# A change to a kernel

A Trainium2 kernel in raw Bass. Each change is traced through the code before it is run; then its result is given, and at the end why.

## The inputs

The reference program's inputs, by name, type and shape:

~~~text
x: float32 [6250, 64]
src: int32 [206250]
dst: int32 [206250]
edge_attr_48: float32 [206250, 48]
edge_type_3: int32 [206250]
L0_gnn_u: float32 [1, 16]
L0_gnn_W1: float32 [112, 256]
L0_gnn_b1: float32 [256]
L0_gnn_W2: float32 [256, 64]
L0_gnn_b2: float32 [64]
L1_gnn_W: float32 [128, 64]
L1_gnn_b: float32 [64]
L2_gnn_W_att: float32 [64, 512]
L2_gnn_att_src: float32 [8, 64]
L2_gnn_att_dst: float32 [8, 64]
L2_gnn_bias_att: float32 [64]
L2_gnn_W1: float32 [64, 128]
L2_gnn_b1: float32 [128]
L2_gnn_W2: float32 [128, 64]
L2_gnn_b2: float32 [64]
L2_gnn_ln1_g: float32 [64]
L2_gnn_ln1_b: float32 [64]
L2_gnn_ln2_g: float32 [64]
L2_gnn_ln2_b: float32 [64]
L3_gnn_W_rel: float32 [3, 64, 64]
L3_gnn_W_self: float32 [64, 64]
L3_gnn_b_self: float32 [64]
~~~

## The kernel

This version passes the check below. Parts that the changes do not touch are left out, as marked.

~~~python
import concourse.bass as bass
from concourse import mybir
from contextlib import ExitStack
f32, i32, bf16 = mybir.dt.float32, mybir.dt.int32, mybir.dt.bfloat16
ALU = mybir.AluOpType
ACT = mybir.ActivationFunctionType
X = mybir.AxisListType.X
P = 128
D = 64
FE = 48
# ... lines 11 to 17 stand in the diff
BIG = 1e30
LN_EPS = 1e-5
def rows_of(n):
    a = n // 16 * 16
    return [(0, a), (a, n)] if a < n else [(0, n)]
class Chain:
    def __init__(self, nc, ctx, name, loops=0):
        self.sem = {k: ctx.enter_context(nc.semaphore(f"{name}_{k}")) for k in ("c", "hw", "sw")}
        self.pace = ctx.enter_context(nc.semaphore(f"{name}_pace"))
        self.loops, self.steps, self.prev = loops, [], None
    def end(self):
        kind = self.steps[-1][2]
        total = sum(1 if k == "c" else 16 * n for _, _, k, n in self.steps if k == kind)
        return self.sem[kind], total * self.loops + 1 if self.loops else total
    def add(self, engine, fn, kind="c", n=1):
        self.steps.append((engine, fn, kind, n))
    def run(self, engine, eng):
        total = {"c": 0, "hw": 0, "sw": 0}
        for _, _, kind, n in self.steps:
            total[kind] += 1 if kind == "c" else 16 * n
        if not any(s[0] == engine for s in self.steps):
            return
        if self.steps[0][0] == engine and self.prev:
            eng.wait_ge(*self.prev.end())
        if self.loops:
            assert self.steps[-1][2] == "c"
            if self.steps[0][0] == engine:
                eng.sem_inc(self.sem["c"], 1)
# ... lines 46 to 51 left out
    def _body(self, engine, eng, i, total, credit):
        count = {"c": credit, "hw": 0, "sw": 0}
        before = "c"
        for e, fn, kind, n in self.steps:
            if e == engine and (count[before] or credit):
                eng.wait_ge(self.sem[before], i * total[before] + count[before])
                if self.loops and engine == "tensor":
                    eng.sem_inc(self.pace, 1)
            if e == engine:
                done = fn(eng, i)
                for d in done if isinstance(done, list) else [done]:
                    d.then_inc(self.sem[kind], 1 if kind == "c" else 16)
            count[kind] += 1 if kind == "c" else 16 * n
            before = kind
def build(nc, x, src, dst, edge_attr, edge_type, w0a, b0a, w0b, b0b, w1, b1, watt, att_s, att_d, batt, wf1, bf1, wf2,
          bf2, g1, be1, g2, be2, w3, b3, out):
    N, E = x.shape[0], src.shape[0]
    T = -(-E // (P * 2 * HALF)) * 2 * HALF
    EP = P * T
    J = -(-(N + 1) // (P * JB)) * JB
    NP = P * J
    HI = NP // P
# ... lines 74 to 83 left out
    h1_d = dram("h1_table", [NP, D])
    as_d = dram("att_src_table", [NP, HEADS])
    hw_d = dram("att_feature_table", [NP, HD])
    y3_d = dram("relation_table", [3 * NP, D])
    run_d = dram("running_sums", [EP, D])
# ... lines 89 to 95 left out
    def per_edge(t):
        return t[0:EP, :].rearrange("(p t) f -> p t f", t=T)
    top = ExitStack()
    with top:
        def sb(name, shape, dt=f32, ctx=top):
            return ctx.enter_context(nc.sbuf_tensor(name, shape, dt))
        def sem(name):
            return top.enter_context(nc.semaphore(name))
        ps = [top.enter_context(nc.psum_tensor(f"bank{b}", [P, 512], f32)) for b in range(8)]
# ... lines 105 to 108 left out
        src_i = sb("src_i", [P, T], i32)
        same = sb("same_dst", [P, T])
        ident = sb("ident", [P, P])
# ... lines 112 to 118 left out
        run = [sb(f"run{h}", [P, HALF, D]) for h in range(2)]
        idx = [sb(f"idx{h}", [P, HALF], i32) for h in range(2)]
        mask = [sb(f"mask{h}", [P, HALF]) for h in range(2)]
        def bc(ap, shape):
            return ap.to_broadcast(shape)
        def normalise(ch, dst_t, src_t, tmp, relu=True, gain=None, shift=None):
# ... lines 125 to 128 left out
            ch.add(V, lambda e, i: e.tensor_scalar(st[:, :], st[:, :], 1.0 / D, None, ALU.mult))
            ch.add(V, lambda e, i: e.tensor_tensor(dst_t[:, :, :], src_t[:, :, :], bc(s3, full), ALU.subtract))
            ch.add(V, lambda e, i: e.tensor_tensor(tmp[:, :, :], dst_t[:, :, :], dst_t[:, :, :], ALU.mult))
            ch.add(V, lambda e, i: e.tensor_reduce(st2[:, :], tmp[:, :, :], X, ALU.add))
            ch.add(V, lambda e, i: e.tensor_scalar(st2[:, :], st2[:, :], 1.0 / D, LN_EPS, ALU.mult, ALU.add))
            ch.add("scalar", lambda e, i: e.activation(st2[:, :], st2[:, :], ACT.Sqrt))
            ch.add(V, lambda e, i: e.reciprocal(st2[:, :], st2[:, :]))
            ch.add(V, lambda e, i: e.tensor_tensor(dst_t[:, :, :], dst_t[:, :, :], bc(q3, full), ALU.mult))
            if relu:
                ch.add(V, lambda e, i: e.tensor_scalar(dst_t[:, :, :], dst_t[:, :, :], 0.0, None, ALU.max))
            if gain is not None:
                ch.add(V, lambda e, i: e.tensor_tensor(dst_t[:, :, :], dst_t[:, :, :],
                                                       bc(gain[:, :].unsqueeze(1), full), ALU.mult))
                ch.add(V, lambda e, i: e.tensor_tensor(dst_t[:, :, :], dst_t[:, :, :],
                                                       bc(shift[:, :].unsqueeze(1), full), ALU.add))
        def stage(*chains):
            for a, b in zip(chains, chains[1:]):
                b.prev = a
            with nc.Block() as block:
                for name in ("sync", "gpsimd", "scalar", "vector", "tensor"):
                    def body(e, name=name):
                        for ch in chains:
                            ch.run(name, e)
                    getter = {"sync": block.sync, "gpsimd": block.gpsimd, "scalar": block.scalar,
                              "vector": block.vector, "tensor": block.tensor}[name]
                    getter(body)
# ... lines 155 to 162 stand in the diff
        iota = sb("iota_row", [P, P], f32, l0)
        lower = sb("strict_lower", [P, P], f32, l0)
        upper = sb("strict_upper", [P, P], f32, l0)
        dumprow = sb("dump_row", [P, 1], f32, l0)
        ones = sb("ones", [P, 1], f32, l0)
        zero = sb("zero", [P, 1024], f32, l0)
        c0 = ExitStack()
        dst_i = sb("dst_i", [P, T], i32, c0)
        dtmp = sb("dst_tmp", [P, T], i32, c0)
        edge_d = sb("edge_of_runs", [P, 3], i32, c0)
# ... lines 173 to 175 left out
        def load_runs(e, tile, flat):
            body = flat[0:(P - 1) * T].rearrange("(p t) -> p t", t=T)
            d = [e.dma_start(tile[a:b, :], body[a:b, :]) for a, b in rows_of(P - 1)]
            return d + [e.dma_start(tile[P - 1:P, 0:TAILE], flat[(P - 1) * T:E].unsqueeze(0))]
        def node_rows(e, tile, flat, back=False):
            body = flat[0:PN * J, :].rearrange("(p j) f -> p j f", j=J)
            pairs = [(tile[a:b, :, :], body[a:b, :, :]) for a, b in rows_of(PN)]
            pairs.append((tile[PN:PN + 1, 0:TAILN, :], flat[PN * J:N, :].unsqueeze(0)))
            return [e.dma_start(b, a) if back else e.dma_start(a, b) for a, b in pairs]
        ch = chain("setup")
        def clear(e, i):
            e.memset(xs[:, :, :], 0.0)
            e.memset(src_i[:, :], 0)
            e.memset(dst_i[:, :], N)
            e.memset(src0[:, :], N)
# ... lines 191 to 229 left out
        def constants(e, i):
            e.iota(iota[:, :], [[1, P]], base=0, channel_multiplier=0, allow_small_or_imprecise_dtypes=True)
            e.iota(dumprow[:, :], [[0, 1]], base=DUMP, channel_multiplier=1, allow_small_or_imprecise_dtypes=True)
            e.iota(link[:, :, :], [[1, J], [J, P]], base=0, channel_multiplier=0, allow_small_or_imprecise_dtypes=True)
            e.affine_select(out=ident[:, :], in_=ident[:, :], compare_op=ALU.not_equal, fill=1.0, base=0,
                            pattern=[[-1, P]], channel_multiplier=1)
            e.affine_select(out=lower[:, :], in_=lower[:, :], compare_op=ALU.is_gt, fill=0.0, base=0,
# ... lines 237 to 241 left out
        def same_a(e, i):
            e.tensor_tensor(same[:, 1:T], dst_i[:, 1:T], dst_i[:, 0:T - 1], ALU.is_equal)
            e.tensor_tensor(same[:, 0:1], dst_i[:, 0:1], prev_d[:, :], ALU.is_equal)
            e.tensor_copy(edge_f[:, :], edge_d[:, :])
            e.tensor_copy(first_i[:, :], dst_i[:, 0:1])
            e.tensor_copy(last_f[:, :], dst_i[:, T - 1:T])
            e.tensor_copy(src0f[:, :], src0[:, :])
# ... lines 249 to 253 left out
        ch.add(V, lambda e, i: e.tensor_tensor(prevf[:, :], edge_f[:, 1:2], edge_f[:, 2:3], ALU.is_equal))
        ch.add(V, lambda e, i: e.scalar_tensor_tensor(linkf[:, :], edge_f[:, 1:2], 1.0, prevf[:, :], ALU.add,
                                                      ALU.mult))
        ch.add(V, lambda e, i: e.tensor_scalar(linkf[:, :], linkf[:, :], -1.0, None, ALU.add))
# ... lines 258 to 274 stand in the diff
                                         "hist_added", "dup", "targets", "val_free", "pace"))
            s_add = [sem(f"l0_acc{k}") for k in range(NACC)]
            s_init, s_tail = sem("l0_init"), sem("l0_tail")
            LOOPS = T // (2 * HALF)
            attr_v = edge_attr[0:P * TF, :].rearrange("(p t) f -> p t f", t=TF)
            with nc.Block() as block:
                @block.sync
# ... lines 282 to 288 stand in the diff
                            e.wait_ge(s_tail, 16)
                            e.dma_start(attr[h][0:REST, HALF - 1, :], edge_attr[P * TF:E, :]).then_inc(s_tail, 16)
                            e.wait_ge(s_tail, 32)
                            e.dma_start(attr[h][:, 0:HALF - 1, :], attr_v[:, t0:TF, :]).then_inc(s_attr[h], 16)
                        else:
                            e.dma_start(attr[h][:, :, :], attr_v[:, bass.ds(t0, HALF), :]).then_inc(s_attr[h], 16)
                    if LOOPS > 1:
                        with e.Fori(0, LOOPS - 1) as i:
                            load(i, 0)
                            load(i, 1)
                    load(LOOPS - 1, 0)
# ... lines 300 to 402 stand in the diff
                    e.sem_inc(s_vfree, 1)
                    e.sem_inc(s_tgt, 2)
                    for k in range(NACC):
                        e.dma_start(acc_d[k][0:1, :], zero[0:1, 0:D]).then_inc(s_add[k], 16)
                    with e.Fori(0, LOOPS) as i:
# ... lines 408 to 414 stand in the diff
                                e.sem_inc(s_acc, 1)
                                e.indirect_dma_start(acc_d[k], bass.IndirectOffsetOnAxis(ap=idx[h][:, r:r + 1], axis=0),
                                                     val[h][:, r, :], None, compute_op=ALU.add).then_inc(s_add[k], 16)
                                if r == NACC - 1:
                                    e.sem_inc(s_vfree, 1)
                    for k in range(NACC):
                        e.wait_ge(s_add[k], 16 * (LOOPS * (2 * HALF // NACC) + 1))
        with ExitStack() as ctx:
            cum = sb("cum", [P, P], f32, ctx)
            before = sb("before", [P, 1], f32, ctx)
# ... lines 425 to 429 left out
            both = sb("both", [P, J, D + FE], f32, ctx)
            bothj = sb("both_step", [P, JB, D + FE], f32, ctx)
            ct = sb("both_t", [D + FE, JB * P], f32, ctx)
            ht = sb("hidden_t", [P, 2, JB * P], f32, ctx)
            w0a_s = sb("w0a", [D + FE, 256], f32, ctx)
# ... lines 435 to 492 left out
            lp.add("scalar", untranspose(ct, D + FE))
            def up0(e, i):
                for c in range(2):
                    for b, (lo, hi) in enumerate(((0, 512), (512, JB * P))):
                        last = e.matmul(ps[2 + 2 * c + b][:, 0:hi - lo], w0a_s[:, c * P:(c + 1) * P], ct[:, lo:hi],
# ... lines 498 to 500 left out
            def relu0(e, i):
                for c in range(2):
                    for b, (lo, hi) in enumerate(((0, 512), (512, JB * P))):
                        last = e.activation(ht[:, c, lo:hi], ps[2 + 2 * c + b][:, 0:hi - lo], ACT.Relu,
# ... lines 505 to 507 left out
            def down0(e, i):
                for j in range(JB):
                    for c in range(2):
                        last = e.matmul(ps[6][:, j * D:(j + 1) * D], ht[:, c, j * P:(j + 1) * P], w0b_s[:, c, :],
# ... lines 512 to 514 left out
            def tiles(bank, n=JB, w=D):
                return ps[bank][:, 0:n * w].rearrange("p (j f) -> p j f", f=w)
            lp.add(V, lambda e, i: e.tensor_tensor(xs[:, bass.ds(i * JB, JB), :], xs[:, bass.ds(i * JB, JB), :],
                                                   tiles(6), ALU.add))
            ch2 = chain("norm1")
            normalise(ch2, hs, xs, part)
# ... lines 521 to 594 stand in the diff
                        e.dma_start(per_edge(run_d)[:, h:h + 1, :], hs[:, 0:1, :]).then_inc(s_st[h], 16)
                    for h in range(2):
                        e.wait_ge(s_st[h], 16)
                    with e.Fori(0, LP) as i:
# ... lines 599 to 605 stand in the diff
        def collect(ch, res, table, tail, w):
            ch.add("gpsimd", lambda e, i: [
                e.indirect_dma_start(res[:, j, :], None, table,
                                     bass.IndirectOffsetOnAxis(ap=last_i[:, j:j + 1], axis=0)) for j in range(J)],
                   "sw", J)
            ch.add("vector", lambda e, i: e.tensor_tensor(res[:, :, :], res[:, :, :],
                                                          bc(nonempty[:, :].unsqueeze(2), [P, J, w]), ALU.mult))
            per = 512 // w
            def carry(e, i):
                for j in range(J):
                    last = e.matmul(ps[j // per][:, (j % per) * w:(j % per + 1) * w], link[:, j, :], tail,
                                    start=True, stop=True)
                return last
            ch.add("tensor", carry)
            def fold(e, i):
                for b in range(-(-J // per)):
                    n = min(per, J - b * per)
                    last = e.tensor_tensor(res[:, b * per:b * per + n, :], res[:, b * per:b * per + n, :],
                                           ps[b][:, 0:n * w].rearrange("p (j f) -> p j f", f=w), ALU.add)
                return last
# ... lines 626 to 632 stand in the diff
            neigh = sb("neigh", [P, J, D], f32, ctx)
            pair = sb("pair", [P, JB, 2 * D], f32, ctx)
            pt = sb("pair_t", [P, JB * P], f32, ctx)
            w1_s = sb("w1", [P, D], f32, ctx)
# ... lines 637 to 641 left out
            collect(ch, neigh, run_d, run[1][:, HALF - 1, :], D)
            ch.add(V, lambda e, i: e.tensor_tensor(neigh[:, :, :], neigh[:, :, :],
                                                   bc(rdeg[:, :].unsqueeze(2), [P, J, D]), ALU.mult))
            lp = chain("dense1", J // JB)
            def join(e, i):
                e.tensor_copy(pair[:, :, 0:D], hs[:, bass.ds(i * JB, JB), :])
                return e.tensor_copy(pair[:, :, D:2 * D], neigh[:, bass.ds(i * JB, JB), :])
# ... lines 649 to 651 left out
            def dense1(e, i):
                for j in range(JB):
                    last = e.matmul(ps[2][:, j * D:(j + 1) * D], pt[:, j * P:(j + 1) * P], w1_s[:, :],
# ... lines 655 to 657 left out
            lp.add(V, lambda e, i: e.tensor_tensor(tmp7[:, :, :], tiles(2), bc(b1_s[:, :].unsqueeze(1), [P, JB, D]),
# ... lines 659 to 708 left out
        alpha = sb("alpha", [P, T, HEADS], f32, att)
        selfw = sb("self_weight", [P, J, HEADS], f32, att)
        with ExitStack() as ctx:
            rows8 = [sb(f"logit_rows{h}", [P, HALF, HEADS], f32, ctx) for h in range(2)]
            s_g = [sem(f"l2a_rows{h}") for h in range(2)]
            s_idx, s_use, s_pace = sem("l2a_staged"), sem("l2a_used"), sem("l2a_pace")
            LP = T // (2 * HALF)
            with nc.Block() as block:
                @block.scalar
                def _(e):
                    with e.Fori(0, LP) as i:
                        for h in range(2):
                            hh = i * 2 + h
                            e.wait_ge(s_use, hh + 1)
                            e.copy(idx[h][:, :], src_i[:, bass.ds(hh * HALF, HALF)]).then_inc(s_idx, 1)
                @block.gpsimd
                def _(e):
                    with e.Fori(0, LP) as i:
                        for h in range(2):
                            hh = i * 2 + h
                            e.wait_ge(s_idx, hh + 1)
                            e.sem_inc(s_pace, 1)
                            for r in range(HALF):
                                e.indirect_dma_start(rows8[h][:, r, :], None, as_d,
                                                     bass.IndirectOffsetOnAxis(ap=idx[h][:, r:r + 1], axis=0))\
                                 .then_inc(s_g[h], 16)
                @block.vector
                def _(e):
                    e.sem_inc(s_use, 2)
                    with e.Fori(0, LP) as i:
                        for h in range(2):
                            e.wait_ge(s_g[h], (i + 1) * 16 * HALF)
                            e.tensor_copy(alpha[:, bass.ds((i * 2 + h) * HALF, HALF), :], rows8[h][:, :, :])\
                             .then_inc(s_use, 1)
        with ExitStack() as ctx:
# ... lines 744 to 824 left out
            for k in range(NCH):
                o, b = rc[k % 2], rc[(k + 1) % 2]
                sx.add("sync", lambda e, i, k=k: e.dma_start(tab[:, :, :], per_edge(spread_d)[:, chunk(k), :]), "hw")
                sx.add(V, scans(same[:, chunk(k)], lambda a: tab[:, :, a], lambda a: tab[:, :, a],
                                lambda a: tabl[:, a:a + 1], ALU.mult, ALU.add, 2 * HEADS))
                sx.add(V, lambda e, i: e.tensor_copy(tabl[:, :], tab[:, TC - 1, :]))
                al = alpha[:, chunk(k), :]
                sx.add(V, lambda e, i, al=al: e.tensor_tensor(al, al, tab[:, :, 0:HEADS], ALU.add))
                sx.add(V, leaky(al, al))
                sx.add(V, lambda e, i, al=al: e.tensor_tensor(al, al, tab[:, :, HEADS:16], ALU.subtract))
                sx.add("scalar", lambda e, i, al=al: e.activation(al, al, ACT.Exp))
                init = (lambda a, b=b: b[:, TC - 1, a:a + 1]) if k else (lambda a: 0.0)
                sx.add(V, scans(same[:, chunk(k)], lambda a, k=k: alpha[:, chunk(k), a], lambda a, o=o: o[:, :, a],
                                init, ALU.mult, ALU.add))
                sx.add("sync", lambda e, i, k=k, o=o: e.dma_start(per_edge(run8_d)[:, chunk(k), :], o[:, :, :]), "hw")
            collect(sx, mx, run8_d, rc[(NCH - 1) % 2][:, TC - 1, :], HEADS)
# ... lines 841 to 843 left out
            sx.add(V, lambda e, i: e.tensor_scalar(am[:, :, 0:HEADS], mx[:, :, :], 1.0 / HEADS, None, ALU.mult))
            sx.add(V, lambda e, i: e.tensor_tensor(selfw[:, :, :], selfw[:, :, :], am[:, :, 0:HEADS], ALU.mult))
# ... lines 846 to 848 left out
            for k in range(NCH):
                sx.add("sync", lambda e, i, k=k: e.dma_start(tab[:, :, :], per_edge(spread_d)[:, chunk(k), :]), "hw")
                sx.add(V, scans(same[:, chunk(k)], lambda a: tab[:, :, a], lambda a: tab[:, :, a],
                                lambda a: tabl[:, a:a + 1], ALU.mult, ALU.add))
                sx.add(V, lambda e, i: e.tensor_copy(tabl[:, 0:HEADS], tab[:, TC - 1, 0:HEADS]))
                al = alpha[:, chunk(k), :]
# ... lines 855 to 862 stand in the diff
            vecs = {n: sb(f"row_{n}", [P, D], f32, ctx) for n in ("batt", "g1", "be1", "g2", "be2", "bf2")}
            wf1_s = sb("wf1", [D, 2 * D], f32, ctx)
            bf1_s = sb("bf1", [P, 1], f32, ctx)
            wf2_s = sb("wf2", [2 * D, D], f32, ctx)
            feat = sb("self_features", [P, JB, HD], f32, ctx)
# ... lines 868 to 870 left out
            t7 = sb("x1_step_t", [D, JB * P], f32, ctx)
            hid = sb("hidden2_t", [P, JB * P], f32, ctx)
            ch = chain("nodes2")
            rowsrc = {"batt": batt, "g1": g1, "be1": be1, "g2": g2, "be2": be2, "bf2": bf2}
# ... lines 875 to 881 stand in the diff
            lp.add(V, lambda e, i: e.tensor_tensor(
                feat[:, :, :].rearrange("p j (a f) -> p (j a) f", f=D),
                feat[:, :, :].rearrange("p j (a f) -> p (j a) f", f=D),
                bc(sw7[:, :, :].rearrange("p j a -> p (j a)").unsqueeze(2), [P, JB * HEADS, D]), ALU.mult))
            lp.add(V, lambda e, i: e.tensor_reduce(self7[:, :, :],
                                                   feat[:, :, :].rearrange("p j (a f) -> p j f a", f=D), X, ALU.add))
            lp.add(V, lambda e, i: e.tensor_tensor(res[:, bass.ds(i * JB, JB), :], res[:, bass.ds(i * JB, JB), :],
# ... lines 889 to 891 left out
            ch2.add(V, lambda e, i: e.tensor_tensor(res[:, :, :], res[:, :, :], hs[:, :, :], ALU.add))
            ch2.add(V, lambda e, i: e.tensor_tensor(res[:, :, :], res[:, :, :],
                                                    bc(vecs["batt"][:, :].unsqueeze(1), full), ALU.add))
            normalise(ch2, x1, res, hs, relu=False, gain=vecs["g1"], shift=vecs["be1"])
            lp2 = chain("ffn", J // JB)
            lp2.add(V, lambda e, i: e.tensor_copy(step7[:, :, :], x1[:, bass.ds(i * JB, JB), :]))
            lp2.add("tensor", transposes(step7, D))
            lp2.add("scalar", untranspose(t7, D))
            def up2(e, i):
                e.matmul(ps[2][:, :], wf1_s[:, :], t7[:, 0:512], start=True, stop=True)
                return e.matmul(ps[3][:, 0:JB * P - 512], wf1_s[:, :], t7[:, 512:JB * P], start=True, stop=True)
            lp2.add("tensor", up2)
            def relu2(e, i):
                e.activation(hid[:, 0:512], ps[2][:, :], ACT.Relu, bias=bf1_s[:, 0:1])
                return e.activation(hid[:, 512:JB * P], ps[3][:, 0:JB * P - 512], ACT.Relu, bias=bf1_s[:, 0:1])
# ... lines 907 to 924 left out
        idx3 = sb("relation_index", [P, T], i32)
        with ExitStack() as ctx:
# ... lines 927 to 941 left out
            lp.add(V, lambda e, i: e.tensor_copy(step7[:, :, :], hs[:, bass.ds(i * JB, JB), :]))
            lp.add("tensor", transposes(step7, D))
            lp.add("scalar", untranspose(t7, D))
            def relate(e, i):
                for j in range(JB):
                    last = e.matmul(ps[2 + j // 2][:, (j % 2) * 256:(j % 2 + 1) * 256], t7[:, j * P:(j + 1) * P],
# ... lines 948 to 950 left out
            def evac3(e, i):
                for j in range(JB):
                    o = ps[2 + j // 2][:, (j % 2) * 256:(j % 2) * 256 + 192].rearrange("p (r f) -> p r f", f=D)
                    last = e.copy(rel[:, :, j, :], o)
                return last
            lp.add("scalar", evac3)
            lp.add("sync", lambda e, i: [
                e.dma_start(per_node(y3_d[r * NP:(r + 1) * NP, :])[:, bass.ds(i * JB, JB), :], rel[:, r, :, :])
                for r in range(3)], "hw", 3)
            def keep(e, i):
                for b in range(4):
                    n = min(2, JB - 2 * b)
                    v = ps[2 + b][:, 0:n * 256].rearrange("p (j f) -> p j f", f=256)[:, :, 192:256]
                    last = e.tensor_tensor(own[:, bass.ds(i * JB + 2 * b, n), :], v,
                                           bc(b3_s[:, :].unsqueeze(1), [P, n, D]), ALU.add)
                return last
            lp.add(V, keep)
# ... lines 968 to 974 stand in the diff
            collect(ch, res, run_d, run[1][:, HALF - 1, :], D)
            ch.add(V, lambda e, i: e.tensor_tensor(res[:, :, :], res[:, :, :], own[:, :, :], ALU.add))
            ch.add(V, lambda e, i: e.scalar_tensor_tensor(res[:, :, :], res[:, :, :], 0.0, xs[:, :, :], ALU.max,
                                                          ALU.add))
            ch.add("sync", lambda e, i: node_rows(e, res, out, back=True), "hw", len(rows_of(PN)) + 1)
            stage(ch)
def kernel(**inputs):
# ... lines 982 to 987 left out
    given = {
        "x": g["x"], "src": g["src"], "dst": g["dst"], "edge_attr": g["edge_attr_48"], "edge_type": g["edge_type_3"],
        "w0a": g["L0_gnn_W1"], "b0a": g["L0_gnn_b1"].reshape(2, 128).T, "w0b": g["L0_gnn_W2"], "b0b": g["L0_gnn_b2"],
# ... lines 991 to 995 left out
        "w3": _np.concatenate([w_rel[0].T, w_rel[1].T, w_rel[2].T, g["L3_gnn_W_self"].T], axis=1),
# ... lines 997 to 1007 left out
~~~

## The check

Each version is built for the chip and then run in the instruction-level simulator with its race detector on. The run must end, and the outputs must be finite and agree with the reference within bounds. A version can fail by a data race, a semaphore race, a deadlock, NaN or inf, wrong values, a read of memory that it has not written, or a refusal by the build. The simulator fills memory that was never written with NaN and refuses most reads of bytes that still belong to an earlier tile. The race detector takes semaphore waits and drains, with what follows from them, as order. Queue order serves between TensorE's matmuls and transposes, except in the row-tile case below; on another engine it does not order a compute instruction's write after an earlier compute instruction's read, whatever the distance. It also counts as data races, when nothing orders them, two engines on one PSUM bank and 32-partition quadrant, reads included; two matmuls from different row tiles of one tiling mode into one bank and quadrant; and two Pool instructions in which different Q7 cores both read or both write the same 16 partitions, the cores being counted from each operand's start partition. A wait on an engine's compute instruction covers its earlier compute instructions. Most reads of SBUF or PSUM bytes last written under another tensor's name are refused, padding included.

## Change 1, to the kernel above

~~~diff
--- before.py
+++ after.py
@@ -11,7 +11,6 @@
 HEADS = 8
 HD = HEADS * D
 HALF = 26
-BHALF = 13
 NACC = 4
 JB = 7
 NCH = 4
@@ -155,8 +154,8 @@
         def chain(name, loops=0):
             return Chain(nc, top, name, loops)
         l0 = ExitStack()
-        src0 = sb("src0", [P, T], i32, l0)
-        src0f = sb("src0f", [P, T], f32, l0)
+        src0 = sb("src0", [P, T + HALF], i32, l0)
+        src0f = sb("src0f", [P, T + HALF], f32, l0)
         dlo = sb("dst_lo", [P, T], f32, l0)
         dhi = sb("dst_hi", [P, T], f32, l0)
         hist = sb("hist", [P, P], f32, l0)
@@ -258,17 +257,19 @@
         ch.add(V, lambda e, i: e.tensor_scalar(link[:, :, :], link[:, :, :], linkf[:, 0:1], None, ALU.is_equal))
         stage(ch)
         c0.close()
+        GROUPS = [(r, min(r + 4, HALF)) for r in range(0, HALF, 4)]
+        NG = len(GROUPS)
+        assert NG % 2
         with ExitStack() as ctx:
             attr = [sb(f"attr{h}", [P, HALF, FE], f32, ctx) for h in range(2)]
             val = [sb(f"val{h}", [P, HALF, D], f32, ctx) for h in range(2)]
-            eq = [sb(f"eq{k}", [P, P], f32, ctx) for k in range(4)]
+            eq = [sb(f"eq{k}", [P, 4, P], f32, ctx) for k in range(2)]
             sfs = [sb(f"src_tile{h}", [P, HALF], f32, ctx) for h in range(2)]
             dups = [sb(f"dups{h}", [P, HALF], f32, ctx) for h in range(2)]
-            scr = [sb(f"scratch{k}", [P, P], f32, ctx) for k in range(4)]
+            scr = [sb(f"scratch{k}", [P, P], f32, ctx) for k in range(8)]
             tgt = sb("target_f", [P, HALF], f32, ctx)
             ohlo = [sb(f"onehot_lo{h}", [P, HALF, P], bf16, ctx) for h in range(2)]
             ohhi = [sb(f"onehot_hi{h}", [P, HALF, HI], bf16, ctx) for h in range(2)]
-            HB = HALF // 2
             s_attr = [sem(f"l0_attr{h}") for h in range(2)]
             s_stage, s_psrc, s_eq, s_sum, s_val, s_hot, s_hist, s_hadd, s_dup, s_tgt, s_vfree, s_acc = (
                 sem(f"l0_{n}") for n in ("staged", "src_rows", "equal", "summed", "values", "onehots", "hist",
@@ -282,7 +283,7 @@
                 def _(e):
                     e.wait_ge(s_init, 1)
                     def load(i, h, last=False):
-                        e.wait_ge(s_sum, (i * 2 + h + 1) * HB + 1)
+                        e.wait_ge(s_sum, (i * 2 + h + 1) * NG + 1)
                         t0 = (i * 2 + h) * HALF
                         if last:
                             e.dma_start(attr[h][:, HALF - 1, :], zero[:, 0:FE]).then_inc(s_tail, 16)
@@ -300,103 +301,106 @@
                     load(LOOPS - 1, 1, last=True)
                 @block.tensor
                 def _(e):
-                    e.sem_inc(s_sum, 2 * HB + 1)
+                    e.sem_inc(s_sum, 2 * NG + 1)
                     e.wait_ge(s_init, 1)
                     with e.Fori(0, LOOPS) as i:
                         for h in range(2):
                             hh = i * 2 + h
                             e.wait_ge(s_stage, hh + 1)
-                            def rows(b):
-                                B = hh * HB + b
-                                e.wait_ge(s_eq, B + 1)
-                                for u in range(2):
-                                    last = e.transpose(ps[(h + b) % 2][:, u * P:(u + 1) * P],
-                                                       bc(sfs[h][:, 2 * b + u:2 * b + u + 1], [P, P]), ident[:, :])
+                            def rows(k):
+                                lo, hi = GROUPS[k]
+                                e.wait_ge(s_eq, hh * NG + k + 1)
+                                for r in range(lo, hi):
+                                    last = e.transpose(ps[(h + k) % 2][:, (r - lo) * P:(r - lo + 1) * P],
+                                                       bc(sfs[h][:, r:r + 1], [P, P]), ident[:, :])
                                 last.then_inc(s_psrc, 1)
-                            def sums(b):
-                                B = hh * HB + b
-                                e.wait_ge(s_eq, B + 3)
-                                e.wait_ge(s_val, B + 1)
-                                if b == 0:
+                            def sums(k):
+                                lo, hi = GROUPS[k]
+                                e.wait_ge(s_eq, hh * NG + k + 3)
+                                e.wait_ge(s_val, hh * NG + k + 1)
+                                if k == 0:
                                     e.wait_ge(s_attr[h], (i + 1) * 16)
-                                for u in range(2):
-                                    o = ps[2 + (h + b) % 2][:, u * D:(u + 1) * D]
-                                    e.matmul(o[:, 0:FE], eq[2 * ((h + b) % 2) + u][:, :], attr[h][:, 2 * b + u, :],
-                                             start=True, stop=True)
-                                    last = e.matmul(o[:, FE:FE + 1], eq[2 * ((h + b) % 2) + u][:, :], ones[:, :],
-                                                    start=True, stop=True)
+                                for r in range(lo, hi):
+                                    o = ps[2 + (h + k) % 2][:, (r - lo) * D:(r - lo + 1) * D]
+                                    same_src = eq[(h + k) % 2][:, r - lo, :]
+                                    e.matmul(o[:, 0:FE], same_src, attr[h][:, r, :], start=True, stop=True)
+                                    last = e.matmul(o[:, FE:FE + 1], same_src, ones[:, :], start=True, stop=True)
                                 last.then_inc(s_sum, 1)
                             rows(0)
+                            for k in range(1, NG):
+                                rows(k)
+                                sums(k - 1)
+                            sums(NG - 1)
                             e.wait_ge(s_hot, hh + 1)
                             e.wait_ge(s_hadd, hh + 1)
                             for r in range(HALF):
                                 last = e.matmul(ps[4][0:HI, 0:P], ohhi[h][:, r, :], ohlo[h][:, r, :],
                                                 start=(r == 0), stop=(r == HALF - 1))
                             last.then_inc(s_hist, 1)
-                            for b in range(1, HB):
-                                rows(b)
-                                sums(b - 1)
-                            sums(HB - 1)
                 @block.vector
                 def _(e):
+                    e.memset(ps[4][:, 0:P], 0.0)
                     for h in range(2):
                         e.memset(val[h][:, :, :], 0.0)
                         last = e.memset(attr[h][:, :, :], 0.0)
                     last.then_inc(s_init, 1)
                     e.sem_inc(s_eq, 2)
-                    e.sem_inc(s_hadd, 1)
+                    e.sem_inc(s_hist, 1)
+                    e.wait_ge(s_init, 1)
                     with e.Fori(0, LOOPS) as i:
                         for h in range(2):
                             hh = i * 2 + h
                             t0 = hh * HALF
+                            e.wait_ge(s_stage, hh + 1)
+                            for k, (lo, hi) in enumerate(GROUPS):
+                                G, n, m = hh * NG + k, hi - lo, (h + k) % 2
+                                e.wait_ge(s_psrc, G + 1)
+                                e.wait_ge(s_sum, G + 2 * NG)
+                                e.wait_ge(s_eq, G + 1)
+                                for r in range(lo, hi):
+                                    e.scalar_tensor_tensor(scr[4 * m + r - lo][:, :], ps[m][:, (r - lo) * P:(r - lo + 1) * P],
+                                                           sfs[h][:, r:r + 1], lower[:, :], ALU.is_equal, ALU.mult,
+                                                           accum_out=dups[h][:, r:r + 1])
+                                e.tensor_tensor(eq[m][:, 0:n, :], ps[m][:, 0:n * P].rearrange("p (r j) -> p r j", j=P),
+                                                bc(sfs[h][:, lo:hi].unsqueeze(2), [P, n, P]), ALU.is_equal)\
+                                 .then_inc(s_eq, 1)
+                            e.wait_ge(s_eq, (hh + 1) * NG + 2)
+                            e.tensor_scalar(dups[h][:, :], dups[h][:, :], 0.0, None, ALU.is_equal).then_inc(s_dup, 1)
+                            e.wait_ge(s_dup, hh * 3 + 1)
+                            e.scalar_tensor_tensor(tgt[:, :], sfs[h][:, :], dumprow[:, 0:1], dups[h][:, :],
+                                                   ALU.subtract, ALU.mult).then_inc(s_dup, 1)
+                            e.wait_ge(s_dup, hh * 3 + 2)
+                            e.tensor_scalar(tgt[:, :], tgt[:, :], dumprow[:, 0:1], None, ALU.add).then_inc(s_dup, 1)
+                            e.wait_ge(s_dup, hh * 3 + 3)
+                            e.wait_ge(s_vfree, hh + 1)
+                            e.tensor_copy(idx[h][:, :], tgt[:, :]).then_inc(s_tgt, 1)
                             e.tensor_tensor(ohlo[h][:, :, :], bc(iota[:, :].unsqueeze(1), [P, HALF, P]),
                                             bc(dlo[:, bass.ds(t0, HALF)].unsqueeze(2), [P, HALF, P]), ALU.is_equal)
                             e.tensor_tensor(ohhi[h][:, :, :], bc(iota[:, 0:HI].unsqueeze(1), [P, HALF, HI]),
                                             bc(dhi[:, bass.ds(t0, HALF)].unsqueeze(2), [P, HALF, HI]),
                                             ALU.is_equal).then_inc(s_hot, 1)
-                            e.wait_ge(s_stage, hh + 1)
-                            for b in range(HB):
-                                B = hh * HB + b
-                                e.wait_ge(s_psrc, B + 1)
-                                e.wait_ge(s_sum, B + 1 + 2 * HB + 1 - 2)
-                                e.wait_ge(s_eq, B + 1)
-                                for u in range(2):
-                                    r = 2 * b + u
-                                    row = ps[(h + b) % 2][:, u * P:(u + 1) * P]
-                                    k = 2 * ((h + b) % 2) + u
-                                    e.scalar_tensor_tensor(scr[k][:, :], row, sfs[h][:, r:r + 1], lower[:, :],
-                                                           ALU.is_equal, ALU.mult, accum_out=dups[h][:, r:r + 1])
-                                    last = e.tensor_scalar(eq[k][:, :], row, sfs[h][:, r:r + 1], None,
-                                                           ALU.is_equal)
-                                last.then_inc(s_eq, 1)
-                            e.wait_ge(s_eq, (hh + 1) * HB + 2)
-                            e.tensor_scalar(dups[h][:, :], dups[h][:, :], 0.0, None, ALU.is_equal).then_inc(s_dup, 1)
-                            e.wait_ge(s_dup, hh * 3 + 1)
-                            e.scalar_tensor_tensor(tgt[:, :], sfs[h][:, :], dumprow[:, 0:1], dups[h][:, :],
-                                                   ALU.subtract, ALU.mult).then_inc(s_dup, 1)
-                            e.wait_ge(s_dup, hh * 3 + 2)
-                            e.tensor_scalar(tgt[:, :], tgt[:, :], dumprow[:, 0:1], None,
-                                            ALU.add).then_inc(s_dup, 1)
-                            e.wait_ge(s_dup, hh * 3 + 3)
-                            e.wait_ge(s_vfree, hh + 1)
-                            e.tensor_copy(idx[h][:, :], tgt[:, :]).then_inc(s_tgt, 1)
                             e.wait_ge(s_hist, hh + 1)
                             e.tensor_tensor(hist[0:HI, :], hist[0:HI, :], ps[4][0:HI, 0:P], ALU.add)\
                              .then_inc(s_hadd, 1)
+                    e.wait_ge(s_hist, 2 * LOOPS + 1)
+                    e.wait_ge(s_hadd, 2 * LOOPS)
+                    e.tensor_tensor(hist[0:HI, :], hist[0:HI, :], ps[4][0:HI, 0:P], ALU.add)
                 @block.scalar
                 def _(e):
                     e.wait_ge(s_init, 1)
                     e.sem_inc(s_val, 2)
+                    e.copy(sfs[0][:, :], src0f[:, 0:HALF]).then_inc(s_stage, 1)
                     with e.Fori(0, LOOPS) as i:
                         for h in range(2):
                             hh = i * 2 + h
-                            e.wait_ge(s_tgt, hh + 1)
-                            e.copy(sfs[h][:, :], src0f[:, bass.ds(hh * HALF, HALF)]).then_inc(s_stage, 1)
+                            e.wait_ge(s_tgt, hh + 2)
+                            e.copy(sfs[1 - h][:, :], src0f[:, bass.ds((hh + 1) * HALF, HALF)]).then_inc(s_stage, 1)
                             e.wait_ge(s_vfree, hh + 1)
-                            for b in range(HB):
-                                e.wait_ge(s_sum, hh * HB + b + 1 + 2 * HB + 1)
-                                e.copy(val[h][:, 2 * b:2 * b + 2, 0:FE + 1],
-                                       ps[2 + (h + b) % 2][:, 0:2 * D].rearrange("p (u f) -> p u f", f=D)[:, :, 0:FE + 1])\
+                            for k, (lo, hi) in enumerate(GROUPS):
+                                n = hi - lo
+                                e.wait_ge(s_sum, hh * NG + k + 1 + 2 * NG + 1)
+                                e.copy(val[h][:, lo:hi, 0:FE + 1],
+                                       ps[2 + (h + k) % 2][:, 0:n * D].rearrange("p (u f) -> p u f", f=D)[:, :, 0:FE + 1])\
                                  .then_inc(s_val, 1)
                 @block.gpsimd
                 def _(e):
@@ -408,7 +412,7 @@
                         for h in range(2):
                             hh = i * 2 + h
                             e.wait_ge(s_tgt, hh + 3)
-                            e.wait_ge(s_val, (hh + 1) * HB + 2)
+                            e.wait_ge(s_val, (hh + 1) * NG + 2)
                             for r in range(HALF):
                                 q, k = divmod(h * HALF + r, NACC)
                                 e.wait_ge(s_add[k], (i * (2 * HALF // NACC) + q) * 16 + 16)
@@ -521,74 +525,103 @@
             ch2.add("sync", lambda e, i: e.dma_start(per_node(h1_d), hs[:, :, :]), "hw")
             stage(ch, lp, ch2)
         l0.close()
-        def edge_pass(name, table, index, gbuf, C, alpha=None):
-            LP = T // (2 * C)
-            s_g = [sem(f"{name}_rows{h}") for h in range(2)]
+        def edge_pass(name, table, index, gbuf, alpha=None):
+            LP = T // (2 * HALF)
+            wide = alpha is not None
+            s_rows = [sem(f"{name}_rows{k}") for k in range(NG if wide else 2)]
             s_st = [sem(f"{name}_store{h}") for h in range(2)]
-            s_idx, s_use, s_step, s_run, s_mul, s_mix = (
-                sem(f"{name}_{n}") for n in ("staged", "used", "step", "run", "scaled", "mixed"))
-            wide = alpha is not None
-            groups = [(0, 8), (8, C)] if wide else []
+            s_idx, s_pace, s_step, s_run, s_mul, s_mix, s_free = (
+                sem(f"{name}_{n}") for n in ("staged", "pace", "step", "run", "scaled", "mixed", "free"))
             with ExitStack() as ctx, nc.Block() as block:
-                astage = [sb(f"{name}_alpha{h}", [P, C, HEADS], f32, ctx) for h in range(2)] if wide else None
+                if wide:
+                    astage = [sb(f"{name}_alpha{h}", [P, HALF, HEADS], f32, ctx) for h in range(2)]
+                    mixed = sb(f"{name}_mixed", [P, 4, D], f32, ctx)
                 @block.scalar
                 def _(e):
                     with e.Fori(0, LP) as i:
                         for h in range(2):
                             hh = i * 2 + h
                             e.wait_ge(s_run, hh + 1)
-                            e.copy(idx[h][:, 0:C], index[:, bass.ds(hh * C, C)])
+                            e.copy(idx[h][:, :], index[:, bass.ds(hh * HALF, HALF)])
                             if wide:
-                                e.copy(astage[h][:, :, :], alpha[:, bass.ds(hh * C, C), :])
-                            e.copy(mask[h][:, 0:C], same[:, bass.ds(hh * C, C)]).then_inc(s_idx, 1)
+                                e.copy(astage[h][:, :, :], alpha[:, bass.ds(hh * HALF, HALF), :])
+                            e.copy(mask[h][:, :], same[:, bass.ds(hh * HALF, HALF)]).then_inc(s_idx, 1)
                 @block.gpsimd
                 def _(e):
                     with e.Fori(0, LP) as i:
                         for h in range(2):
                             hh = i * 2 + h
                             e.wait_ge(s_idx, hh + 1)
-                            e.sem_inc(s_use, 1)
-                            for r in range(C):
-                                e.indirect_dma_start(gbuf[h][:, r, :], None, table,
-                                                     bass.IndirectOffsetOnAxis(ap=idx[h][:, r:r + 1], axis=0))\
-                                 .then_inc(s_g[h], 16)
+                            e.sem_inc(s_pace, 1)
+                            for k, (lo, hi) in enumerate(GROUPS):
+                                if wide:
+                                    e.wait_ge(s_free, hh * NG + k + 1)
+                                    e.sem_inc(s_pace, 1)
+                                for r in range(lo, hi):
+                                    to = gbuf[0 if wide else h][:, r, :]
+                                    e.indirect_dma_start(to, None, table,
+                                                         bass.IndirectOffsetOnAxis(ap=idx[h][:, r:r + 1], axis=0))\
+                                     .then_inc(s_rows[k if wide else h], 16)
                 @block.vector
                 def _(e):
                     e.sem_inc(s_run, 2)
-                    e.memset(run[1][:, C - 1, :], 0.0).then_inc(s_step, 1)
+                    if wide:
+                        e.sem_inc(s_free, NG)
+                    e.memset(run[1][:, HALF - 1, :], 0.0).then_inc(s_step, 1)
                     with e.Fori(0, LP) as i:
                         for h in range(2):
                             hh = i * 2 + h
-                            e.wait_ge(s_g[h], (i + 1) * 16 * C)
+                            def step(r, row):
+                                before_row = run[h][:, r - 1, :] if r else run[1 - h][:, HALF - 1, :]
+                                e.wait_ge(s_step, hh * HALF + r + 1)
+                                e.scalar_tensor_tensor(run[h][:, r, :], before_row, mask[h][:, r:r + 1], row,
+                                                       ALU.mult, ALU.add).then_inc(s_step, 1)
+                            def scale(k):
+                                lo, hi = GROUPS[k]
+                                e.wait_ge(s_rows[k], (hh + 1) * 16 * (hi - lo))
+                                g3 = gbuf[0][:, lo:hi, :].rearrange("p r (a f) -> p (r a) f", f=D)
+                                a3 = astage[h][:, lo:hi, :].rearrange("p r a -> p (r a)").unsqueeze(2)
+                                e.tensor_tensor(g3, g3, bc(a3, [P, (hi - lo) * HEADS, D]), ALU.mult)\
+                                 .then_inc(s_mul, 1)
+                            def steps(k):
+                                lo, hi = GROUPS[k]
+                                G = hh * NG + k
+                                e.wait_ge(s_mix, G + 1)
+                                e.wait_ge(s_step, hh * HALF + lo + 1)
+                                g4 = gbuf[0][:, lo:hi, (HEADS - 1) * D:HD]
+                                o = ps[(h * NG + k) % 2][:, 0:(hi - lo) * D].rearrange("p (r f) -> p r f", f=D)
+                                e.tensor_tensor(mixed[:, 0:hi - lo, :], o, g4, ALU.add).then_inc(s_free, 1)
+                                e.wait_ge(s_free, G + NG + 1)
+                                for r in range(lo, hi):
+                                    step(r, mixed[:, r - lo, :])
                             e.wait_ge(s_idx, hh + 1)
+                            e.wait_ge(s_st[h], i * 16 + 16)
                             if wide:
-                                g4 = gbuf[h][:, :, :].rearrange("p r (a f) -> p (r a) f", f=D)
-                                a4 = astage[h][:, :, :].rearrange("p r a -> p (r a)").unsqueeze(2)
-                                e.tensor_tensor(g4, g4, bc(a4, [P, C * HEADS, D]), ALU.mult).then_inc(s_mul, 1)
-                                e.wait_ge(s_mix, hh + 1)
-                            e.wait_ge(s_st[h], i * 16 + 16)
-                            for r in range(C):
-                                before_row = run[h][:, r - 1, :] if r else run[1 - h][:, C - 1, :]
-                                row = ps[2 * h + r // 8][:, (r % 8) * D:(r % 8 + 1) * D] if wide else gbuf[h][:, r, :]
-                                e.wait_ge(s_step, hh * C + r + 1)
-                                last = e.scalar_tensor_tensor(run[h][:, r, :], before_row, mask[h][:, r:r + 1], row,
-                                                              ALU.mult, ALU.add).then_inc(s_step, 1)
-                            e.wait_ge(s_step, (hh + 1) * C + 1)
+                                scale(0)
+                                for k in range(1, NG):
+                                    scale(k)
+                                    steps(k - 1)
+                                steps(NG - 1)
+                            else:
+                                e.wait_ge(s_rows[h], (i + 1) * 16 * HALF)
+                                for r in range(HALF):
+                                    step(r, gbuf[h][:, r, :])
+                            e.wait_ge(s_step, (hh + 1) * HALF + 1)
                             e.sem_inc(s_run, 1)
                 if wide:
                     @block.tensor
                     def _(e):
                         with e.Fori(0, LP) as i:
                             for h in range(2):
-                                hh = i * 2 + h
-                                e.wait_ge(s_mul, hh + 1)
-                                e.wait_ge(s_run, hh + 1)
-                                g4 = gbuf[h][:, :, :].rearrange("p r (a f) -> p r a f", f=D)
-                                for n, (lo, hi) in enumerate(groups):
-                                    for a in range(HEADS):
-                                        last = e.matmul(ps[2 * h + n][:, 0:(hi - lo) * D], ident[:, :],
-                                                        g4[:, lo:hi, a, :], start=(a == 0), stop=(a == HEADS - 1))
-                                last.then_inc(s_mix, 1)
+                                for k, (lo, hi) in enumerate(GROUPS):
+                                    G = (i * 2 + h) * NG + k
+                                    e.wait_ge(s_mul, G + 1)
+                                    e.wait_ge(s_free, G + NG - 1)
+                                    g4 = gbuf[0][:, lo:hi, :].rearrange("p r (a f) -> p r a f", f=D)
+                                    for a in range(HEADS - 1):
+                                        last = e.matmul(ps[(h * NG + k) % 2][:, 0:(hi - lo) * D], ident[:, :],
+                                                        g4[:, :, a, :], start=(a == 0), stop=(a == HEADS - 2))
+                                    last.then_inc(s_mix, 1)
                 @block.sync
                 def _(e):
                     for h in range(2):
@@ -599,7 +632,7 @@
                         for h in range(2):
                             hh = i * 2 + h
                             e.wait_ge(s_run, hh + 3)
-                            e.dma_start(per_edge(run_d)[:, bass.ds(hh * C, C), :], run[h][:, 0:C, :])\
+                            e.dma_start(per_edge(run_d)[:, bass.ds(hh * HALF, HALF), :], run[h][:, :, :])\
                              .then_inc(s_st[h], 16)
                     for h in range(2):
                         e.wait_ge(s_st[h], 16 * (LP + 1))
@@ -626,7 +659,7 @@
             ch.add("vector", fold)
         with ExitStack() as ctx:
             g = [sb(f"rows_l1_{h}", [P, HALF, D], f32, ctx) for h in range(2)]
-            edge_pass("l1", h1_d, src_i, g, HALF)
+            edge_pass("l1", h1_d, src_i, g)
         asn = sb("att_src_node", [P, J, HEADS])
         adn = sb("att_dst_node", [P, J, HEADS])
         with ExitStack() as ctx:
@@ -855,8 +888,8 @@
                 sx.add(V, lambda e, i, al=al: e.tensor_tensor(al, al, tab[:, :, 0:HEADS], ALU.mult))
             stage(sx)
         with ExitStack() as ctx:
-            g = [sb(f"rows_l2_{h}", [P, BHALF, HD], f32, ctx) for h in range(2)]
-            edge_pass("l2", hw_d, src_i, g, BHALF, alpha)
+            g = [sb("rows_l2", [P, HALF, HD], f32, ctx)]
+            edge_pass("l2", hw_d, src_i, g, alpha)
         with ExitStack() as ctx:
             res = sb("att_out", [P, J, D], f32, ctx)
             x1 = sb("x1", [P, J, D], f32, ctx)
@@ -875,7 +908,7 @@
             ch.add("sync", lambda e, i: [e.dma_start(vecs[n][:, :], rowsrc[n].partition_broadcast(P)) for n in vecs] +
                    [e.dma_start(wf1_s[:, :], wf1), e.dma_start(bf1_s[:, :], bf1), e.dma_start(wf2_s[:, :], wf2)],
                    "hw", 9)
-            collect(ch, res, run_d, run[1][:, BHALF - 1, :], D)
+            collect(ch, res, run_d, run[1][:, HALF - 1, :], D)
             lp = chain("self_edges", J // JB)
             lp.add(V, lambda e, i: e.tensor_copy(sw7[:, :, :], selfw[:, bass.ds(i * JB, JB), :]))
             lp.add("sync", lambda e, i: e.dma_start(feat[:, :, :], per_node(hw_d)[:, bass.ds(i * JB, JB), :]), "hw")
@@ -968,7 +1001,7 @@
             stage(ch, lp)
         with ExitStack() as ctx:
             g = [sb(f"rows_l3_{h}", [P, HALF, D], f32, ctx) for h in range(2)]
-            edge_pass("l3", y3_d, idx3, g, HALF)
+            edge_pass("l3", y3_d, idx3, g)
         with ExitStack() as ctx:
             res = sb("rel_sum", [P, J, D], f32, ctx)
             ch = chain("nodes3")
~~~

### Trace

1. Hunks in order.
- BHALF goes.
- `src0` and `src0f` grow to `T + HALF` columns.
- GROUPS and NG are added; `eq` becomes 2 tiles of [P, 4, P], and `scr` becomes 8 tiles.
- Sync load: its `s_sum` threshold uses NG.
- Layer 0 tensor: groups of up to 4 rows on banks 0/1 and 2/3; the histogram on bank 4 moves to the end of a tile.
- Vector: `memset` of bank 4, grouped compare, one-hots later, histogram add one tile late, and a final add.
- Scalar: `sfs` is staged one tile ahead.
- Gpsimd: the `s_val` threshold uses NG.
- `edge_pass`: wide mode gets one `gbuf`, a semaphore per group, `s_free`, `mixed`, and banks 0/1.
- Callers and `collect` use HALF.

2. Groups: `range(0, 26, 4)` gives (0,4)…(20,24),(24,26), so NG = 7 and the assert holds. With G = 7hh + k, (h + k) % 2 equals G % 2, including G=6 (bank 0) to G=7 (bank 1). Four transposes fill 512 fp32 columns, exactly one bank. Sums use 256 columns.

3. Are `src0f`'s new columns written? `e.memset(src0[:, :], N)` and `e.tensor_copy(src0f[:, :], src0[:, :])` take the whole tiles. On the last trip hh = 2·LOOPS−1, the slice is T to T+26, inside the tile. The loads of `src0` are left out. The attribute layout it must match is by TF columns plus a REST column, not `load_runs`' layout, so no printed line shows a shape mismatch.

4. Banks 0/1: `s_eq` starts at 2. `rows(k)` waits for G+1, so G−1 groups are compared, the last being G−2, the bank's previous reader. The vector compare of G waits for `s_psrc` G+1. Its `s_sum >= G + 14` against the start of 15 means G−1 sums done, so `eq[m]` of G−2 has been consumed. `s_eq >= G + 1` also covers `scr` of G−2. At G=0 and 1 the initial values suffice; at G=7 `s_sum` must be 21, six sums, which are issued without needing tile 1.

5. Banks 2/3: `sums(k)` waits for `s_eq` G+3 (group G compared) and `s_val` G+1 (copy G−2 done, start 2). Scalar waits for `s_sum` at G+16, sum G done. Each single matmul has start=True; clearing bits leaves the neighbour columns' data, as the Trainium skill's PSUM page states. The attr load for hh=2 needs `s_sum` 22 = 15+7, tile 0 finished.

6. Histogram: vector raises `s_hist` to 1 after the memset of bank 4 and waits for `s_init`, whose increment sits on a later memset and covers it. Tile 0: `s_hist >= 1`, adds zeros, `s_hadd` = 1. Tensor's tile 0 histogram needs `s_hadd >= 1`, then makes `s_hist` 2. Tile 1 adds the histogram of tile 0. The end waits for 2·LOOPS+1 and adds the last tile. Could vector's and tensor's increments of `s_hist` swap? No: tensor's first follows `s_hadd`, which follows the first wait. Bank 4 is never held by both engines, and successive updates of `hist` are ordered through tensor.

7. One-hots: the write for tile hh+2 follows the wait `s_hist >= hh+2` at tile hh+1, which is the histogram of hh, the last reader of that half. Tensor waits for `s_hot` hh+1, then `s_hadd`, both issued by vector without needing this histogram. No cycle appears.

8. Staging: scalar at hh=0 copies `sfs[1]` with `s_tgt >= 2`; at hh=1 it needs 3, meaning `idx` of tile 0 written and all readers of `sfs[0]` finished. The last prefetch needs 2·LOOPS+1, so tile 2·LOOPS−2 is complete.

9. Can vector's first `s_tgt` increment now overtake gpsimd's `sem_inc(s_tgt, 2)`? The initial copy no longer waits for it, and vector's `s_vfree >= 1` is met one instruction earlier. But vector group 6 needs `s_sum` 20, five sums; sum 2 needs `s_val` 3, hence scalar's copy of group 0, which follows `s_tgt >= 2`. That orders the increments. The same chain orders the next tile's `tgt` write after the previous `idx` copy: scalar's next-tile copies follow `s_tgt >= hh+3`. Gpsimd's scatter waits for `s_val` 7(hh+1)+2, all seven copies.

10. Vector tail: `s_eq >= 7(hh+1)+2` covers the compare increments and the earlier `accum_out` writes of `dups`. Each later step has its `s_dup` wait. Each compare has one PSUM input.

11. Narrow edge passes: `s_rows[h] >= (i+1)·416` waits for all 26 gathers. Scalar reuses `idx[h]` after `s_run` hh+1 with start 2. Run stores are guarded by `s_st[h]`. This closes.

12. Wide gathers: `s_free` starts at 7, and gather G waits for G+1, so group G−7 is free in the single buffer. For G=7 that is 8: group 0's mixed add is done, and it followed `s_mix` 1, so tensor's reads are done. `s_rows[k]` wants (hh+1)·64, or 32 for the last group. It counts every gather issued, and the next round is held by `s_free`.

13. Wide tensor: `s_free >= G+6` means G−1 groups done, so the bank of G−2 is read out. `s_mul` G+1 covers the scaled rows. It sums heads 0–6, and vector adds columns 448:512, head 7; no head is missed or doubled. The `mixed` add waits for `s_mix` (with transitive order after the scale) and `s_step` hh·26+lo+1, all earlier readers of `mixed`. Then `s_free >= G+8` orders the steps after it. For G=0: 8 = 7+1. For the last k=6, n=2 and columns 0:128 were written.

14. Wide progress: scale(k) of tile 1 needs gathers that wait only for tile 0 groups already stepped, and `s_idx` 2, which needs `s_run` 2, present initially. `astage[h]` is rewritten after tile hh's `s_run`. No cycle.

15. Space: `gbuf` is 26·512·4 = 53248 bytes against 2·26624, equal. `astage` adds 832, `mixed` 1024. Layer 0 adds about 4 KiB plus 208 bytes, from a total that cannot be formed. Semaphores grow by eight. The name `l2_mixed` serves both a semaphore and an SBUF tensor; the Trainium skill does not say that this is refused.

16. Forecast: no fault is found. The riskiest new access is the refill of the single `gbuf`, closed by `e.wait_ge(s_free, hh * NG + k + 1)`. What remains is unseen space and naming. A pass is expected.

Verdict before the run: it passes the check (chance of passing: 83 in 100).

### Result

The version passed the check.

## Why change 1 passed

A near version read memory that it had not written, or went out of bounds:

~~~text
RuntimeError: Attempt to read data for psum tensor bank4 (id: 5) accessed memory that's uninitialized
~~~

From that version to this one:

~~~diff
--- before.py
+++ after.py
@@ -340,4 +340,5 @@
                 @block.vector
                 def _(e):
+                    e.memset(ps[4][:, 0:P], 0.0)
                     for h in range(2):
                         e.memset(val[h][:, :, :], 0.0)
@@ -345,6 +346,6 @@
                     last.then_inc(s_init, 1)
                     e.sem_inc(s_eq, 2)
-                    e.sem_inc(s_hadd, 1)
                     e.sem_inc(s_hist, 1)
+                    e.wait_ge(s_init, 1)
                     with e.Fori(0, LOOPS) as i:
                         for h in range(2):
@@ -383,5 +384,5 @@
                              .then_inc(s_hadd, 1)
                     e.wait_ge(s_hist, 2 * LOOPS + 1)
-                    e.wait_ge(s_hadd, 2 * LOOPS + 1)
+                    e.wait_ge(s_hadd, 2 * LOOPS)
                     e.tensor_tensor(hist[0:HI, :], hist[0:HI, :], ps[4][0:HI, 0:P], ALU.add)
                 @block.scalar
~~~

The riskiest place is layer 0's histogram, which vector now adds one tile late. At tile 0 nothing has been accumulated, yet vector still reads `ps[4][0:HI, 0:P]`. Its `e.wait_ge(s_hist, hh + 1)` is met by its own `e.sem_inc(s_hist, 1)`. `e.memset(ps[4][:, 0:P], 0.0)` supplies zeros for that read, and `e.wait_ge(s_init, 1)` orders the memset first, because the increment sits on a later vector memset.

The near version had the `s_hist` credit but no memset. The message names `bank4` as uninitialized, most likely that first add. It also gave `s_hadd` a credit of 1, so tensor's tile 0 histogram was not held behind vector's first read. An overlap or a double count there is not run. This version drops the credit: tensor's `e.wait_ge(s_hadd, hh + 1)` needs the first add finished, and the final threshold falls from `2 * LOOPS + 1` to `2 * LOOPS`, matching the loop's adds.

The deciding rule is the check's: no read of memory the run has not written. The message confirms it. The PSUM page of the Trainium skill adds that contents persist from earlier kernels, so the unwritten read could bring stale values into `hist` on a chip.

The trace in hindsight. Step 6 decided it: it starts `s_hist` at 1, adds zeros at tile 0, holds tensor's first histogram until `s_hadd` is 1, and orders the memset through `s_init`. Its counts recompute: 2·LOOPS adds in the loop, 2·LOOPS+1 for the last `s_hist`, then one final add.

Step 16 ranked the `gbuf` refill as riskiest; step 12 closes it, but the near failure lay in bank 4. Step 3 rested partly on left-out loads of `src0`. Step 15 left two doubts, total space and the shared name `l2_mixed`; the pass settles both for this build and simulator.

To carry over. When a PSUM consumer is moved one trip behind its producer by a semaphore credit, check what the first trip reads, who wrote it and what orders that write, and whether the reverse semaphore's credit and final threshold still match.
